# A change to a kernel

A Trainium2 kernel in raw Bass. Each change is traced through the code before it is run; then its result is given, and at the end why.

## The inputs

From the reference program:

~~~python
kernel_name = 'mk_vit_tower_d1_tok_img1024_r4_9dff96'
~~~

The reference program's inputs, by name, type and shape:

~~~text
x: float32 [64, 3, 96, 96]
L0_tok_w: float32 [256, 768]
L0_tok_b: float32 [256]
L0_tok_cls_token: float32 [256]
L0_tok_pos: float32 [37, 256]
L0_attn_time_decay: float32 [256]
L0_attn_time_first: float32 [256]
L0_attn_time_mix_k: float32 [1, 1, 256]
L0_attn_time_mix_v: float32 [1, 1, 256]
L0_attn_time_mix_r: float32 [1, 1, 256]
L0_attn_W_key: float32 [256, 256]
L0_attn_W_value: float32 [256, 256]
L0_attn_W_receptance: float32 [256, 256]
L0_attn_W_output: float32 [256, 256]
L0_ffn_gate_w: float32 [8, 256]
L0_ffn_beta: float32 [8]
L0_ffn_gate_proj_w: float32 [8, 256, 512]
L0_ffn_up_proj_w: float32 [8, 256, 512]
L0_ffn_down_proj_w: float32 [8, 512, 256]
L0_ffn_shared_gate_w: float32 [1, 256, 512]
L0_ffn_shared_up_w: float32 [1, 256, 512]
L0_ffn_shared_down_w: float32 [1, 512, 256]
~~~

## The kernel

This version passes the check below. Parts that the changes do not touch are left out, as marked.

~~~python
from contextlib import ExitStack, contextmanager
import numpy as np
import concourse.bass as bass
from concourse import mybir
ALU = mybir.AluOpType
ACT = mybir.ActivationFunctionType
AX = mybir.AxisListType
F32 = mybir.dt.float32
F32R = mybir.dt.float32r
F16 = mybir.dt.float16
I32 = mybir.dt.int32
P = 128
NB = 64
GRID = 6
PATCH = 16
NPATCH = GRID * GRID
T = NPATCH + 1
S = T + 1
N = NB * S
NT = N // P
C = 256
KC = C // P
F = 3 * PATCH * PATCH
FK = 7
FP = 116
CH = 8
CW = CH * S
NC = NB // CH
E = 8
NE = E + 1
M = 512
MC = M // P
TOPK = 2
RT = (TOPK * N) // P + E - 1
# ... lines 35 to 37 left out
NF = NT + RT
EARLY = 6
LATE_AT = 3
LATE_D_AT = 9
LARGEST_AT = (12, 24, 35)
SUM_AT = R1 + 4
EPS = 1e-5
NEG = -1e38
XSCALE = 256.0
SCALED = 14
CONSTS = 3 * P + E + NT * E + RT * E
MAGIC = 8388608.0
assert R0 % 2 == 0 and R1 % 2 == 1 and N % P == 0 and NB % CH == 0 and FK * FP >= F + T + 2 and (NT - 1) % 3 == 0 and (NT - 1) // 3 == EARLY
@contextmanager
def in_steps(engine, first, end, step):
    assert first % step == 0 and end % step == 0
    with engine.Fori(first // step, end // step) as n:
        yield n * step
def wait_apart(engine, sem, value, passed):
    engine.wait_ge(sem, value)
    engine.sem_inc(passed, 1)
class Count:
    def __init__(self, sem):
        self.sem, self.at, self.n = sem, 0, 0
    def up(self, instruction):
        instruction.then_inc(self.sem, 1)
        self.at = self.at + 1
        self.n += 1
        return self.at
def vit_block(nc, x, w_tok, w_attn, chan, w_gate, beta, w_gu, w_down, consts, out):
    ctx = ExitStack()
    with ctx:
        base = (nc.sbuf_base + 31) // 32 * 32
        ctx.enter_context(nc.sbuf_tensor("arena", [P, (nc.sbuf_top - base) // 4 - 16], F32))
        top = base + ((nc.sbuf_top - base) // 4 - 16) * 4
        where = {"at": base}
        def place(name, shape, dt, at=None):
            size = int(np.prod(shape[1:])) * (2 if dt == F16 else 4)
            size = (size + 31) // 32 * 32
            if at is None:
                at = where["at"]
                where["at"] = at + size
                assert where["at"] <= top, name
            return nc.alloc_sbuf_tensor_at(name, shape, dt, offset=at), at + size
        def sem(name):
            return ctx.enter_context(nc.semaphore(name))
        WGU, _ = place("WGU", [P, NE, 2, KC, 2, M], F16)
        WD, _ = place("WD", [P, NE, 2, MC, C], F32R)
# ... lines 86 to 88 left out
        H, h_end = place("H", [P, NT, C], F32)
# ... lines 90 to 93 left out
        XS, _ = place("XS", [P, NT, 2 * C], F16)
        CH_, _ = place("CHAN", [P, 5, KC], F32)
        UV, _ = place("UV", [P, 4, KC], F32)
        GW, _ = place("GW", [P, KC, E], F32)
        BETA, _ = place("BETA", [P, E], F32)
        AM, _ = place("AM", [P, 2], F32)
        AMALL, _ = place("AMALL", [P, 2], F32)
        SBITS, _ = place("SBITS", [P, 2], I32)
        EXPO, _ = place("EXPO", [P, 2], I32)
        INV, _ = place("INV", [P, NE, 2], I32)
        EPSH, _ = place("EPSH", [P, 2], F32)
        STAT, _ = place("STAT", [P, 3, 6], F32)
        MV, _ = place("MV", [P, 3, 2], F32)
        VE, _ = place("VE", [P, 3, 1], F32)
        RSTD, _ = place("RSTD", [P, 3, 1], F32)
        LG, _ = place("LG", [P, NT, E], F32)
        POS, _ = place("POS", [P, TOPK, NT], I32)
        CW2, _ = place("CW2", [P, TOPK, NT], F32)
        EID, _ = place("EID", [1, NF], I32)
        CONST, _ = place("CONST", [P, CONSTS], F32)
        ZERO, _ = place("ZERO", [P, 2 * C], F16)
        IDENTH, _ = place("IDENTH", [P, P], F16)
# ... lines 116 to 128 left out
        XN, a = place("XN", [P, 3, C], F32, a)
# ... lines 130 to 136 left out
        Q, _ = place("Q", [P, 1 + KC * CW], F32, ys)
        assert a <= d_late + 3 * 8192
        RAWD, a = place("RAWD", [P, 2, MC * C], F32, raw_d)
        assert a <= d_late + 3 * 8192
        RAWGU, a = place("RAWGU", [P, 2, 2 * KC * M], F32, xnt_end)
# ... lines 142 to 174 left out
        LATE_GU = [place(f"LATE_GU{n}", [P, 2 * KC * M], F32, at)[0]
                   for n, at in enumerate((gu_late + 2 * half, gu_late + 4 * half, d_late))]
        LATE_D = [place(f"LATE_D{n}", [P, MC * C], F32, d_late + at * half)[0] for n, at in enumerate((2, 4, 5))]
        BANK = [ctx.enter_context(nc.psum_tensor(f"bank{n}", [P, 512], F32)) for n in range(8)]
        XTURN = BANK[5][:, 0:C].bitcast(F16)
        xs_slot = nc.dram_tensor("xs_slot", [RT * P, 2 * C], F16, kind="Internal").ap()
        y_slot = nc.dram_tensor("y_slot", [RT * P, C], F32, kind="Internal").ap()
        IDENT = CONST[:, 0:P]
        TRI = CONST[:, P:2 * P]
        ONES = CONST[:, 2 * P:3 * P]
        REV = CONST[:, 3 * P:3 * P + E]
        RESET = CONST[:, 3 * P + E:3 * P + E + NT * E]
        TILES = CONST[0:1, 3 * P + E + NT * E:CONSTS].rearrange("p (j e) -> p j e", e=E)
        DECAY, FIRST, MIX = CH_[:, 0, :], CH_[:, 1, :], CH_[:, 2:5, :]
        Wv, Uv, UWv = UV[:, 0, :], CH_[:, 1, :], UV[:, 2, :]
        INVF = INV.bitcast(F32) if hasattr(INV, "bitcast") else INV[:, :, :].bitcast(F32)
        SCALE = SBITS[:, :].bitcast(F32)
        def flat(ap):
            return ap.rearrange("p k n -> p (k n)")
        def halves(bank, width):
            return bank[:, 0:2 * width].rearrange("p (k n) -> p k n", k=2)
        w_tok_loaded = sem("w_tok_loaded")
        x_loaded = [sem(f"x_loaded{u}") for u in range(3)]
        small_loaded = sem("small_loaded")
        raw_loaded = sem("raw_loaded")
        consts_set = sem("consts_set")
        tok_done = sem("tok_done")
        h_ready = sem("h_ready")
        var_ready = sem("var_ready")
        rstd_ready = sem("rstd_ready")
        xn_ready = sem("xn_ready")
        xn_turned = sem("xn_turned")
        xnt_ready = sem("xnt_ready")
        am_ready = sem("am_ready")
        amall_ready = sem("amall_ready")
        scale_ready = sem("scale_ready")
        high_ready = sem("high_ready")
        low_ready = sem("low_ready")
        dlow_ready = sem("dlow_ready")
        act_passed, dve_passed, pool_passed, sp_passed = (
            sem(f"{e}_passed_wait") for e in ("scalar", "vector", "gpsimd", "sync"))
        vstep = sem("vector_step")
        astep = sem("scalar_step")
        decay_ready = sem("decay_ready")
# ... lines 219 to 235 left out
        res_ready = sem("res_ready")
        xs_ready = sem("xs_ready")
# ... lines 238 to 267 left out
        def late_raw(q):
            return LATE_GU[q - EARLY][:, :], LATE_D[q - EARLY][:, :]
        def by_part(raw_gu):
            r = raw_gu.rearrange("p (g k m) -> p g k m", g=2, k=KC)
            return [r[:, g] for g in range(2)]
        block = ctx.enter_context(nc.Block())
        @block.sync
        def _(sp):
            sp.dma_start(WTOK[:, :, :], w_tok).then_inc(w_tok_loaded, 16)
            for u in range(3):
                sp.dma_start(XIN[:, u], x[u]).then_inc(x_loaded[u], 16)
            def load_raw(q):
                if not isinstance(q, int) or q >= 1:
                    sp.wait_ge(raw_loaded, 32 * q)
                sp.dma_start(RAWGU[:, bass.ds(q % 2, 1), :].rearrange("p a n -> p (a n)"),
                             w_gu[bass.ds(q, 1)].rearrange("a p n -> (a p) n")).then_inc(raw_loaded, 16)
                sp.dma_start(RAWD[:, bass.ds(q % 2, 1), :].rearrange("p a n -> p (a n)"),
                             w_down[bass.ds(q, 1)].rearrange("a p n -> (a p) n")).then_inc(raw_loaded, 16)
            def load_tiles(q):
                for u in range(3):
                    sp.wait_ge(tok_done, 3 * q + u - 2)
                    sp.dma_start(XIN[:, u], x[bass.ds(3 * q + u, 1)].rearrange("a p f n -> (a p) f n"))\
                      .then_inc(x_loaded[u], 16)
            load_raw(0)
            load_tiles(1)
            load_raw(1)
            with sp.Fori(2, EARLY) as q:
                load_tiles(q)
                wait_apart(sp, low_ready, q - 1, sp_passed)
                wait_apart(sp, dlow_ready, q - 1, sp_passed)
                load_raw(q)
            sp.wait_ge(tok_done, NT - 3)
            sp.dma_start(XIN[:, 0], x[NT - 1]).then_inc(x_loaded[0], 16)
            sp.wait_ge(consts_set, 1)
            sp.dma_start(xs_slot.rearrange("(t p) n -> p t n", p=P),
                         ZERO[:, :].rearrange("p (a n) -> p a n", a=1).broadcast_to([P, RT, 2 * C]))\
              .then_inc(zero_stored, 16)
            sp.wait_ge(y_ready, NC)
            for n in (0, 1):
                sp.dma_start(late_raw(EARLY + n)[0], w_gu[EARLY + n]).then_inc(late_gu[n], 16)
            sp.dma_start(late_raw(EARLY + 1)[1], w_down[EARLY + 1]).then_inc(late_d[1], 16)
            sp.wait_ge(xs_ready, 2 * NT)
            sp.wait_ge(xn_turned, 2 * NT)
            sp.dma_start(late_raw(NE - 1)[0], w_gu[NE - 1]).then_inc(late_gu[2], 16)
            for n in (0, 2):
                sp.dma_start(late_raw(EARLY + n)[1], w_down[EARLY + n]).then_inc(late_d[n], 16)
            def load_xr(j, u):
                if not isinstance(j, int) or j >= R0 + 2:
                    sp.wait_ge(x_turned, j - 1)
                sp.dma_start(XR[:, u], xs_slot[bass.ds((j - R0) * P, P), :]).then_inc(xr_loaded[u], 16)
            sp.wait_ge(scattered, 16 * TOPK * NT)
            load_xr(R0, 0)
            load_xr(R0 + 1, 1)
            with in_steps(sp, R0 + 2, R1 - 1, 2) as j:
                for u in range(2):
                    load_xr(j + u, u)
            load_xr(R1 - 1, 0)
            for i in range(NT):
                sp.wait_ge(out_ready, i + 1)
                sp.dma_start(out[i * P:(i + 1) * P, :], H[:, i, :]).then_inc(out_stored, 16)
            sp.wait_ge(out_stored, 16 * NT)
        @block.tensor
        def _(pe):
            def tok(i, u):
                pe.wait_ge(x_loaded[u], 16 * (i // 3 + 1))
                for f in range(FK):
                    last = nc.tensor.matmul(BANK[u][:, 0:C], XIN[:, u, f, :], WTOK[:, f, :],
                                            start=f == 0, stop=f == FK - 1)
                last.then_inc(tok_done, 1)
            def turn(i, u, count):
                pe.wait_ge(xn_ready, count + 1)
                for k in range(KC):
                    last = nc.tensor.transpose(BANK[3 + u][:, k * P:(k + 1) * P], XN[:, u, k * P:(k + 1) * P], IDENT)
                last.then_inc(xn_turned, 1)
            pe.wait_ge(w_tok_loaded, 16)
            pe.wait_ge(small_loaded, 16 * 7)
            tok(0, 0)
            with in_steps(pe, 0, NT - 1, 3) as b:
                for u in range(3):
                    tok(b + (u + 1), (u + 1) % 3)
                    turn(b + u, u, b + u)
            turn(NT - 1, (NT - 1) % 3, NT - 1)
            def kvr(c):
                pe.wait_ge(xnt_ready, NT)
                for o in range(3):
                    pe.wait_ge(mixed, 3 * c + o + 1)
                    if not isinstance(c, int):
                        pe.wait_ge(kvr_copied, 3 * c)
                    for m in range(KC):
                        for k in range(KC):
                            last = nc.tensor.matmul(BANK[2 * o + m][:, 0:CW], WA[:, o, k, m * P:(m + 1) * P],
                                                    XM[:, o, k, :], start=k == 0, stop=k == KC - 1)
                    last.then_inc(kvr_done, 1)
            kvr(0)
            with pe.Fori(1, NC) as c:
                kvr(c)
            def wo(i, u):
                pe.wait_ge(ys_ready, i + 1)
                for k in range(KC):
                    last = nc.tensor.matmul(BANK[u][:, 0:C], YS[:, u, k, :], WA[:, 3, k, :], start=k == 0, stop=k == KC - 1)
                last.then_inc(wo_done, 1)
            def gate(i, u):
                pe.wait_ge(xt3_ready, i + 1)
                if not isinstance(i, int) or i >= 1:
                    pe.wait_ge(logits_ready, i)
                for k in range(KC):
                    last = nc.tensor.matmul(BANK[6][:, 0:E], XT3[:, u, k, :], GW[:, k, :], start=k == 0, stop=k == KC - 1)
                last.then_inc(gate_done, 1)
# ... lines 376 to 379 left out
            def token_tiles(b):
                for u in range(3):
                    wo(b + (u + 2), (u + 2) % 3)
                    turn(b + (u + 1), (u + 1) % 3, b + (NT + u + 1))
                    gate(b + u, u)
# ... lines 385 to 393 left out
            def turn_x(j, u, shared):
                if shared:
                    pe.wait_ge(xs_ready, 2 * NT)
                    x = XS[:, bass.ds(j if not isinstance(j, int) or j < R0 else j - RT, 1), :]\
                        .rearrange("p a n -> p (a n)")
# ... lines 399 to 419 left out
            def turn_hidden(j, u):
                pe.wait_ge(hid_ready, j + 1)
                if not isinstance(j, int) or j >= 1:
                    pe.wait_ge(hlo_ready, j)
                for m in range(MC):
                    last = nc.tensor.transpose(BANK[4][:, m * P:(m + 1) * P], ACTV[:, u, m * P:(m + 1) * P], IDENT)
                last.then_inc(ht_done, 1)
            def down(j, u, e):
                pe.wait_ge(hlo_ready, j + 1)
                if not isinstance(j, int) or j >= 2:
                    pe.wait_ge(y_copied, j - 1)
                n = 0
                for m in range(MC):
                    for hid, wh in ((HHI, 0), (HHI, 1), (HLO, 0)):
                        w = WD[:, bass.ds(e, 1), wh, m, :].rearrange("p a n -> p (a n)")
                        last = nc.tensor.matmul(BANK[6 + u][:, 0:C], hid[:, u, m, :], w,
                                                start=n == 0, stop=n == 3 * MC - 1)
                        n += 1
                last.then_inc(down_done, 1)
            pe.wait_ge(logits_ready, NT)
            pe.wait_ge(ident_ready, 1)
            pe.wait_ge(low_ready, 1)
            pe.wait_ge(dlow_ready, 1)
            def feed(j, u, e, e2, turn_next):
                gate_up(j, u, e)
                if turn_next is not None:
                    turn_x(j + 1, 1 - u, turn_next)
                turn_hidden(j - 1, 1 - u)
                down(j - 2, u, e2)
            def chosen_expert(j):
                return pe.value_load(EID[0:1, bass.ds(j, 1)], min_val=0, max_val=NE - 1)
            SHARED, ROUTED_NEXT = True, False
# ... lines 452 to 469 left out
            pe.wait_ge(eid_ready, 1)
            pe.wait_ge(low_ready, NE)
            feed(R0, 0, chosen_expert(R0), 0, ROUTED_NEXT)
            feed(R0 + 1, 1, chosen_expert(R0 + 1), 0, ROUTED_NEXT)
            pe.wait_ge(dlow_ready, NE)
            with in_steps(pe, R0 + 2, R1 - 1, 2) as j:
                for u in range(2):
                    feed(j + u, u, chosen_expert(j + u), chosen_expert(j + (u - 2)), ROUTED_NEXT)
            for j in (R1 - 1, R1, R1 + 1, R1 + 2):
                feed(j, j % 2, chosen_expert(j) if j < R1 else 0, chosen_expert(j - 2) if j < R1 + 2 else 0, SHARED)
            for j in range(R1 + 3, NF - 1):
                feed(j, j % 2, 0, 0, SHARED)
            feed(NF - 1, 1, 0, 0, None)
            turn_hidden(NF - 1, 1)
            down(NF - 2, 0, 0)
            down(NF - 1, 1, 0)
        @block.scalar
        def _(act):
            for dst, src in ((CONST, consts), (CH_, chan), (GW, w_gate), (BETA, beta)):
                act.dma_start(dst[tuple(slice(None) for _ in dst.shape)], src).then_inc(small_loaded, 16)
            for o in range(0, 3):
                n = (0, 2, 3, 4)
                act.dma_start(WA[:, n[o]:n[o + 1]], w_attn[:, n[o]:n[o + 1]]).then_inc(small_loaded, 16)
            step = Count(astep)
            act.wait_ge(small_loaded, 16 * 7)
            nc.scalar.activation(UV[:, 1, :], DECAY, ACT.Exp).then_inc(decay_ready, 1)
            def copy_h(i, u):
                act.wait_ge(tok_done, i + 1)
                nc.scalar.activation(H[:, bass.ds(i, 1), :].rearrange("p a n -> p (a n)"), BANK[u][:, 0:C], ACT.Copy)\
                  .then_inc(h_ready, 1)
            def copy_xnt(i, u):
                act.wait_ge(xn_turned, i + 1)
                nc.scalar.activation(XNT[:, :, bass.ds(i * P + 1, P)], halves(BANK[3 + u], P), ACT.Copy)\
                  .then_inc(xnt_ready, 1)
            def high_gu(q, gu):
                act.wait_ge(scale_ready, q + 1)
                for g in range(2):
                    nc.scalar.activation(WGU[:, bass.ds(q, 1), g, :, 0, :].rearrange("p a k m -> p (a k) m"),
                                         gu[g], ACT.Copy, scale=SCALE[:, g:g + 1]).then_inc(high_ready, 1)
            def high_d(q, raw):
                nc.scalar.activation(WD[:, bass.ds(q, 1), 0].rearrange("p a m n -> p (a m n)"), raw, ACT.Copy)\
                  .then_inc(high_ready, 1)
            def raw_gu(q):
                r = RAWGU[:, bass.ds(q % 2, 1), :].rearrange("p a (g k m) -> p (a g) k m", g=2, k=KC)
                return [r[:, g] for g in range(2)]
            copy_h(0, 0)
            with in_steps(act, 0, NT - 1, 3) as b:
                for u in range(3):
                    copy_h(b + (u + 1), (u + 1) % 3)
                    copy_xnt(b + u, u)
                q = b // 3
                high_gu(q, raw_gu(q))
                high_d(q, RAWD[:, bass.ds(q % 2, 1), :].rearrange("p a n -> p (a n)"))
            copy_xnt(NT - 1, (NT - 1) % 3)
            def copy_kvr(c):
                s = c % 2
                act.wait_ge(kvr_done, 3 * c + 1)
                if not isinstance(c, int):
                    act.wait_ge(args_ready, 4 * c)
                for m in range(KC):
                    i = nc.scalar.activation(KS[:, m, :], BANK[m][:, 0:CW], ACT.Copy)
                i.then_inc(kvr_copied, 1)
                act.wait_ge(kvr_done, 3 * c + 2)
                for m in range(KC):
                    i = nc.scalar.activation(VS[:, bass.ds(s, 1), m, :].rearrange("p a n -> p (a n)"),
                                             BANK[2 + m][:, 0:CW], ACT.Copy)
                i.then_inc(kvr_copied, 1)
                act.wait_ge(kvr_done, 3 * c + 3)
                for m in range(KC):
                    nc.scalar.activation(RN[:, bass.ds(s, 1), m, :].rearrange("p a n -> p (a n)"),
                                         BANK[4 + m][:, 0:CW], ACT.Relu, scale=-1.0)
                for m in range(KC):
                    i = nc.scalar.activation(RE[:, bass.ds(s, 1), m, :].rearrange("p a n -> p (a n)"),
                                             BANK[4 + m][:, 0:CW], ACT.Abs)
                i.then_inc(kvr_copied, 1)
                wait_apart(act, kvr_copied, 3 * c + 3, act_passed)
                re = RE[:, bass.ds(s, 1)].rearrange("p a k n -> p (a k n)")
                step.up(nc.scalar.activation(re, re, ACT.Exp, scale=-1.0))
            def exps(c):
                for n, scale in enumerate((1.0, -1.0, -1.0, 1.0)):
                    act.wait_ge(args_ready, 4 * c + n + 1)
                    nc.scalar.activation(flat(AE[:, n]), flat(AE[:, n]), ACT.Exp, scale=scale).then_inc(exps_ready, 1)
            def ratio(c):
                act.wait_ge(den_ready, c + 1)
                nc.scalar.activation(flat(DEN[:, :, :]), flat(DEN[:, :, :]), ACT.Ln).then_inc(ln_ready, 1)
                act.wait_ge(s_ready, c + 1)
                nc.scalar.activation(flat(DEN[:, :, :]), flat(DEN[:, :, :]), ACT.Exp, scale=-1.0).then_inc(e_ready, 1)
# ... lines 557 to 564 left out
            def copy_ys(i, u):
                act.wait_ge(y_ready, NC)
                nc.scalar.activation(YS[:, u], XNT[:, :, bass.ds(i * P + 1, P)], ACT.Copy).then_inc(ys_ready, 1)
            def copy_xt3(i, u):
                act.wait_ge(xn_turned, i + (NT + 1))
                nc.scalar.activation(XT3[:, u], halves(BANK[3 + u], P), ACT.Copy).then_inc(xt3_ready, 1)
            def copy_logits(i):
                act.wait_ge(gate_done, i + 1)
                nc.scalar.activation(LG[:, bass.ds(i, 1), :].rearrange("p a n -> p (a n)"), BANK[6][:, 0:E], ACT.Copy)\
                  .then_inc(logits_ready, 1)
# ... lines 575 to 590 left out
            def silu(j, u, e):
                act.wait_ge(g_done, j + 1)
                if not isinstance(j, int) or j >= 2:
                    act.wait_ge(ht_done, j - 1)
                nc.scalar.activation(ACTV[:, u], BANK[u][:, :], ACT.Silu,
                                     scale=INVF[:, bass.ds(e, 1), 0]).then_inc(silu_ready, 1)
            def hidden_high(j, u):
                act.wait_ge(ht_done, j + 1)
                if not isinstance(j, int) or j >= 2:
                    act.wait_ge(down_done, j - 1)
                nc.scalar.activation(HHI[:, u].rearrange("p m n -> p (m n)"), BANK[4][:, :], ACT.Copy)\
                  .then_inc(hhi_ready, 1)
            def store_y(j, u):
                act.wait_ge(y_copied, j + 1)
                act.dma_start(y_slot[bass.ds((j - R0) * P, P), :], Y[:, u]).then_inc(y_stored[u], 16)
            def feed(j, u, e, store):
                silu(j, u, e)
                hidden_high(j - 1, 1 - u)
                if store:
                    store_y(j - 2, u)
            def chosen_expert(j):
                return act.value_load(EID[0:1, bass.ds(j, 1)], min_val=0, max_val=NE - 1)
# ... lines 613 to 615 left out
            for j in range(1, R0):
# ... lines 617 to 620 left out
                if j == LATE_D_AT:
                    for n in range(NE - EARLY):
                        act.wait_ge(late_d[n], 16)
                        if n == 0:
                            act.wait_ge(low_ready, NE)
                        else:
                            act.wait_ge(dlow_ready, EARLY + n)
                        high_d(EARLY + n, late_raw(EARLY + n)[1])
            act.wait_ge(eid_ready, 1)
# ... lines 630 to 635 left out
            feed(R1 + 2, 1, 0, False)
            with in_steps(act, R1 + 3, NF, 2) as j:
                for u in range(2):
                    feed(j + u, u, 0, False)
            hidden_high(NF - 1, 1)
        @block.vector
        def _(dve):
            step = Count(vstep)
            def then(mark):
                dve.wait_ge(vstep, mark)
            def after(instruction):
                then(step.up(instruction))
            step.up(nc.vector.memset(XNT[:, :, 0:1], 0.0))
            step.up(nc.vector.memset(W38[:, :, :], 0.0))
            step.up(nc.vector.memset(EID[:, :], 0))
            nc.vector.memset(EPSH[:, 1:2], -0.5).then_inc(var_ready, 1)
            dve.wait_ge(decay_ready, 1)
            after(nc.vector.tensor_scalar(Wv, UV[:, 1, :], -1.0, None, ALU.mult))
            step.up(nc.vector.tensor_tensor(UWv, Uv, Wv, ALU.add))
            for k in range(KC):
                after(nc.vector.tensor_scalar(W38[:, k, :], W38[:, k, :], Wv[:, k:k + 1], None, ALU.add))
            after(nc.vector.memset(W38[:, :, :].rearrange("p k (b s) -> p k b s", s=S)[:, :, :, 0], 2 * NEG))
            def norm(i, u, count):
                h = H[:, bass.ds(i, 1), :].rearrange("p a n -> p (a n)")
                wait_apart(dve, vstep, step.up(nc.vector.bn_stats(STAT[:, u], h)), dve_passed)
                after(nc.vector.bn_aggr(MV[:, u], STAT[:, u]))
                nc.vector.tensor_scalar(VE[:, u], MV[:, u, 1:2], EPS, None, ALU.add).then_inc(var_ready, 1)
                dve.wait_ge(rstd_ready, count + 1)
                nc.vector.tensor_scalar(XN[:, u], h, MV[:, u, 0:1], RSTD[:, u], ALU.subtract, ALU.mult)\
                  .then_inc(xn_ready, 1)
            def largest(q, gu):
                nc.vector.tensor_reduce(AM[:, :], gu, AX.X, ALU.max,
                                        apply_absolute_value=True).then_inc(am_ready, 1)
            def scales(q):
                dve.wait_ge(amall_ready, q + 1)
                after(nc.vector.tensor_scalar(EXPO[:, :], AMALL[:, :].bitcast(I32), 0x7F800000, None, ALU.bitwise_and))
                inv = INV[:, bass.ds(q, 1), :].rearrange("p a n -> p (a n)")
                after(nc.vector.tensor_scalar(inv, EXPO[:, :], float(30 << 23), float((SCALED + 8) << 23),
                                              ALU.max, ALU.subtract))
                nc.vector.tensor_scalar(SBITS[:, :], inv, -1.0, float(246 << 23), ALU.mult, ALU.add)\
                  .then_inc(scale_ready, 1)
            def split_low(q, gu, high):
                dve.wait_ge(scale_ready, q + 1)
                for g in range(2):
                    dve.wait_ge(high_ready, high + (g + 1))
                    w = WGU[:, bass.ds(q, 1), g].rearrange("p a k h m -> p (a k) h m")
                    last = nc.vector.scalar_tensor_tensor(w[:, :, 1], gu[g], SCALE[:, g:g + 1], w[:, :, 0],
                                                          ALU.mult, ALU.subtract)
                last.then_inc(low_ready, 1)
            def raw_gu(q):
                r = RAWGU[:, bass.ds(q % 2, 1), :].rearrange("p a (g k m) -> p (a g) k m", g=2, k=KC)
                return [r[:, g] for g in range(2)]
            start, per = step.at, 6
            with in_steps(dve, 0, NT - 1, 3) as b:
                q = b // 3
                step.at = start + q * (3 * 2 + 2)
                n0 = step.n
                dve.wait_ge(h_ready, b + 1)
                norm(b, 0, b)
                dve.wait_ge(raw_loaded, 32 * q + 32)
                largest(q, RAWGU[:, bass.ds(q % 2, 1), :].rearrange("p a (g n) -> p (a g) n", g=2))
                dve.wait_ge(h_ready, b + 2)
                norm(b + 1, 1, b + 1)
                scales(q)
                dve.wait_ge(h_ready, b + 3)
                norm(b + 2, 2, b + 2)
                split_low(q, raw_gu(q), 3 * q)
                assert step.n - n0 == 8
            step.at = start + EARLY * 8
            dve.wait_ge(h_ready, NT)
            norm(NT - 1, 0, NT - 1)
            nc.vector.tensor_copy(IDENTH[:, :], IDENT).then_inc(ident_ready, 1)
            dve.wait_ge(dlow_ready, EARLY)
            step.up(nc.vector.memset(O[:, 0:1], NEG))
            step.up(nc.vector.memset(PB[:, 0:1], 0.0))
            after(nc.vector.memset(Q[:, 0:1], 0.0))
            dve.wait_ge(xnt_ready, NT)
            dve.wait_ge(tok_done, NT)
            def mix(c):
                dve.wait_ge(diff_ready, c + 1)
                xx = XNT[:, :, bass.ds(c * CW, CW)]
                for o in range(3):
                    if not isinstance(c, int) or c >= 1:
                        dve.wait_ge(kvr_done, 3 * c - 2 + o)
                    for k in range(KC):
                        i = nc.vector.scalar_tensor_tensor(XM[:, o, k, :], D[:, k, :], MIX[:, o, k:k + 1], xx[:, k, :],
                                                           ALU.mult, ALU.add)
                    i.then_inc(mixed, 1)
            def scan_max(c):
                dve.wait_ge(kvr_copied, 3 * c + 1)
                after(nc.vector.memset(KS[:, :, :].rearrange("p k (b s) -> p k b s", s=S)[:, :, :, 0], NEG))
                after(nc.vector.tensor_tensor_scan(O[:, 1:], flat(W38[:, :, :]), flat(KS[:, :, :]), NEG, ALU.add, ALU.max))
                if not isinstance(c, int) or c >= 1:
                    dve.wait_ge(bv_ready, c)
                for k in range(KC):
# ... lines 731 to 734 left out
                for n, op in ((0, ALU.min), (1, ALU.max)):
                    for k in range(KC):
                        i = nc.vector.tensor_scalar(AE[:, n, k, :], AE[:, 3, k, :], UWv[:, k:k + 1], 0.0, ALU.add, op)
                    i.then_inc(args_ready, 1)
                nc.vector.tensor_scalar(flat(AE[:, 2]), flat(AE[:, 3]), 0.0, None, ALU.max).then_inc(args_ready, 1)
                dve.wait_ge(args_ready, 4 * c + 3)
                nc.vector.tensor_scalar(flat(AE[:, 3]), flat(AE[:, 3]), 0.0, None, ALU.min).then_inc(args_ready, 1)
            def scan_sums(c):
                dve.wait_ge(exps_ready, 4 * c + 2)
                a2, b2, bb, aa = (flat(AE[:, n]) for n in range(4))
                step.up(nc.vector.tensor_tensor_scan(Q[:, 1:], a2, b2, 0.0, ALU.mult, ALU.add))
                q_mark = step.at
                dve.wait_ge(kvr_copied, 3 * c + 2)
                vs = VS[:, bass.ds(c % 2, 1)].rearrange("p a k n -> p (a k n)")
                step.up(nc.vector.tensor_tensor(b2, b2, vs, ALU.mult))
                bv_mark = step.at
                dve.wait_ge(exps_ready, 4 * c + 4)
                then(q_mark)
                step.up(nc.vector.tensor_tensor(flat(DEN[:, :, :]), aa, Q[:, 0:KC * CW], ALU.mult))
                d_mark = step.at
                then(bv_mark)
                after(nc.vector.tensor_tensor_scan(PB[:, 1:], a2, b2, 0.0, ALU.mult, ALU.add))
                if not isinstance(c, int) or c >= 1:
                    dve.wait_ge(num_ready, c)
                nc.vector.tensor_tensor(flat(T1[:, :, :]), aa, PB[:, 0:KC * CW], ALU.mult).then_inc(t1_ready, 1)
                after(nc.vector.tensor_tensor(flat(DEN[:, :, :]), flat(DEN[:, :, :]), bb, ALU.add))
                dve.wait_ge(astep, c + 1)
                nc.vector.scalar_tensor_tensor(flat(DEN[:, :, :]), RE[:, bass.ds(c % 2, 1)].rearrange("p a k n -> p (a k n)"),
                                               1.0, flat(DEN[:, :, :]), ALU.add, ALU.mult).then_inc(den_ready, 1)
            def finish(c):
                dve.wait_ge(e_ready, c + 1)
                dve.wait_ge(num_ready, c + 1)
                nc.vector.tensor_tensor(XNT[:, :, bass.ds(c * CW + 1, CW)], NUM[:, :, :], DEN[:, :, :], ALU.mult)\
                  .then_inc(y_ready, 1)
            PER = 9
# ... lines 770 to 775 left out
            assert step.n - n0 == PER, step.n - n0
            with dve.Fori(1, NC - 1) as c:
                step.at = start + PER * c
                scan_max(c)
                mix(c + 1)
                finish(c - 1)
                scan_sums(c)
            step.at = start + PER * (NC - 1)
            scan_max(NC - 1)
            finish(NC - 2)
            scan_sums(NC - 1)
            finish(NC - 1)
            def tile_out(i, u):
                dve.wait_ge(wo_done, i + 1)
                h = H[:, bass.ds(i, 1), :].rearrange("p a n -> p (a n)")
                nc.vector.tensor_tensor(h, BANK[u][:, 0:C], h, ALU.add).then_inc(res_ready, 1)
                wait_apart(dve, res_ready, i + 1, dve_passed)
                norm(i, u, i + NT)
                dve.wait_ge(xn_ready, i + NT + 1)
                xs = XS[:, bass.ds(i, 1), :].rearrange("p a (h n) -> p (a h) n", h=2)
                nc.vector.tensor_scalar(xs[:, 0], XN[:, u], XSCALE, None, ALU.mult).then_inc(xs_ready, 1)
                dve.wait_ge(xs_ready, 2 * i + 1)
                nc.vector.scalar_tensor_tensor(xs[:, 1], XN[:, u], XSCALE, xs[:, 0], ALU.mult, ALU.subtract)\
                  .then_inc(xs_ready, 1)
            start = step.at
            with in_steps(dve, 0, NT - 1, 3) as b:
                for u in range(3):
                    step.at = start + b * 2 + 2 * u
                    tile_out(b + u, u)
            step.at = start + 2 * (NT - 1)
            tile_out(NT - 1, 0)
            def copy_xt(j, u):
                dve.wait_ge(x_turned, j + 1)
                if not isinstance(j, int) or j >= 2:
                    dve.wait_ge(u_done, j - 1)
                nc.vector.tensor_copy(XT[:, u].rearrange("p k n -> p (k n)"), XTURN).then_inc(xt_ready, 1)
            def hidden(j, u, e):
                dve.wait_ge(silu_ready, j + 1)
                dve.wait_ge(u_done, j + 1)
                nc.vector.scalar_tensor_tensor(ACTV[:, u], BANK[2 + u][:, :], INVF[:, bass.ds(e, 1), 1], ACTV[:, u],
                                               ALU.mult, ALU.mult).then_inc(hid_ready, 1)
            def hidden_low(j, u):
                dve.wait_ge(hhi_ready, j + 1)
                nc.vector.tensor_tensor(HLO[:, u].rearrange("p m n -> p (m n)"), BANK[4][:, :],
                                        HHI[:, u].rearrange("p m n -> p (m n)"), ALU.subtract).then_inc(hlo_ready, 1)
            copy_xt(0, 0)
            copy_xt(1, 1)
            dve.wait_ge(logits_ready, NT)
            rev = REV.rearrange("p (a e) -> p a e", a=1).broadcast_to(R8)
            def over_e(ap):
                return ap.rearrange("p (t a) -> p t a", a=1).broadcast_to(R8)
            after(nc.vector.tensor_tensor(LB[:, :, :], LG[:, :, :],
                                          BETA[:, :].rearrange("p (a e) -> p a e", a=1).broadcast_to(R8), ALU.add))
            for w in range(TOPK):
# ... lines 830 to 834 left out
                if w == 0:
                    after(nc.vector.scalar_tensor_tensor(LB[:, :, :], OH[:, 0], NEG, LB[:, :, :], ALU.mult, ALU.add))
            nc.vector.tensor_tensor(LB[:, :, :], OH[:, 0], OH[:, 1], ALU.add).then_inc(chosen, 1)
            for w in range(TOPK):
                after(nc.vector.tensor_tensor(EQ[:, :, :], OH[:, w], LG[:, :, :], ALU.mult))
# ... lines 840 to 844 left out
            def late_down_low(q):
                dve.wait_ge(high_ready, 2 * NE + q + 1)
                nc.vector.tensor_tensor(WD[:, q, 1].rearrange("p m n -> p (m n)"), late_raw(q)[1],
                                        WD[:, q, 0].rearrange("p m n -> p (m n)").bitcast(F32), ALU.subtract)\
                  .then_inc(dlow_ready, 1)
            def add_y(j, u):
                dve.wait_ge(down_done, j + 1)
                i = j if j < R0 else j - RT
                nc.vector.tensor_tensor(H[:, i], BANK[6 + u][:, 0:C], H[:, i], ALU.add).then_inc(y_copied, 1)
            def copy_y(j, u):
                dve.wait_ge(down_done, j + 1)
                if not isinstance(j, int) or j >= R0 + 2:
                    dve.wait_ge(y_stored[u], 8 * (j - R0 - u))
                nc.vector.tensor_copy(Y[:, u], BANK[6 + u][:, 0:C]).then_inc(y_copied, 1)
            def feed(j, u, e, out_y, copy_next=True):
                hidden(j, u, e)
                if copy_next:
                    copy_xt(j + 1, 1 - u)
                hidden_low(j - 1, 1 - u)
                out_y(j - 2, u)
# ... lines 865 to 879 left out
            after(nc.vector.tensor_reduce(EIDF[:, :], GE[:, :, 0:E - 1], AX.X, ALU.add))
            nc.vector.tensor_scalar(EID[:, R0:R1], EIDF[:, :], 1.0, None, ALU.add).then_inc(eid_ready, 1)
            after(nc.vector.tensor_scalar(TIL[:, 2], TIL[:, 2], float(P), None, ALU.mult))
            after(nc.vector.tensor_tensor(INC[:, :, :], INC[:, :, :], TOT[:, :, :], ALU.subtract))
# ... lines 884 to 917 left out
            def add_routed(first, end):
                for w in range(TOPK):
                    for i in range(first, end):
                        if w == 0:
                            dve.wait_ge(gathered[i], 16 * TOPK)
                            dve.wait_ge(y_copied, i + 1 if i < SH0 else i + RT + 1)
                        done = nc.vector.scalar_tensor_tensor(H[:, i], ROUTED[:, w, i], CW2[:, w, i:i + 1],
                                                              H[:, i], ALU.mult, ALU.add)
# ... lines 926 to 929 left out
                    if w == 0:
                        dve.wait_ge(summed, mark.n)
            dve.wait_ge(coef_ready, 1)
            at = 0
# ... lines 934 to 944 left out
                at += 2
        @block.gpsimd
        def _(pool):
            nc.gpsimd.memset(ZERO[:, :], 0.0).then_inc(consts_set, 1)
            def inv_sqrt(u, count):
                pool.wait_ge(var_ready, count + 2)
                nc.gpsimd.tensor_tensor(RSTD[:, u], VE[:, u], EPSH[:, 1:2], ALU.pow).then_inc(rstd_ready, 1)
            def all_largest(q):
                wait_apart(pool, am_ready, q + 1, pool_passed)
                nc.gpsimd.partition_all_reduce(AMALL[:, :], AM[:, :], P,
                                               bass.bass_isa.ReduceOp.max).then_inc(amall_ready, 1)
            def split_down_low(q, raw):
                pool.wait_ge(high_ready, 3 * q + 3)
                w = WD[:, bass.ds(q, 1)].rearrange("p a h m n -> p (a h) (m n)")
                nc.gpsimd.tensor_tensor(w[:, 1], raw, w[:, 0].bitcast(F32), ALU.subtract).then_inc(dlow_ready, 1)
            with in_steps(pool, 0, NT - 1, 3) as b:
                q = b // 3
                inv_sqrt(0, b)
                all_largest(q)
                inv_sqrt(1, b + 1)
                inv_sqrt(2, b + 2)
                split_down_low(q, RAWD[:, bass.ds(q % 2, 1), :].rearrange("p a n -> p (a n)"))
            inv_sqrt(0, NT - 1)
            pool.wait_ge(xnt_ready, NT)
            def diff(c):
                if not isinstance(c, int) or c >= 1:
                    pool.wait_ge(mixed, 3 * c)
                nc.gpsimd.tensor_tensor(D[:, :, :], XNT[:, :, bass.ds(c * CW + 1, CW)], XNT[:, :, bass.ds(c * CW, CW)],
                                        ALU.subtract).then_inc(diff_ready, 1)
            def numerator(c):
                pool.wait_ge(exps_ready, 4 * c + 3)
                pool.wait_ge(kvr_copied, 3 * c + 2)
                if not isinstance(c, int) or c >= 1:
                    pool.wait_ge(y_ready, c)
                vs = VS[:, bass.ds(c % 2, 1)].rearrange("p a k n -> p (a k n)")
                nc.gpsimd.tensor_tensor(flat(NUM[:, :, :]), flat(AE[:, 2]), vs, ALU.mult).then_inc(bv_ready, 1)
                pool.wait_ge(bv_ready, c + 1)
                pool.wait_ge(t1_ready, c + 1)
                nc.gpsimd.tensor_tensor(flat(NUM[:, :, :]), flat(NUM[:, :, :]), flat(T1[:, :, :]), ALU.add)\
                  .then_inc(num_ready, 1)
                pool.wait_ge(ln_ready, c + 1)
                nc.gpsimd.tensor_tensor(flat(DEN[:, :, :]), flat(DEN[:, :, :]),
                                        RN[:, bass.ds(c % 2, 1)].rearrange("p a k n -> p (a k n)"), ALU.add)\
                  .then_inc(s_ready, 1)
            pool.wait_ge(tok_done, NT)
            diff(0)
            diff(1)
# ... lines 992 to 1001 left out
            inv_sqrt(0, 2 * NT - 1)
            pool.wait_ge(zero_stored, 16)
            for n, (w, i) in enumerate((w, i) for w in range(TOPK) for i in range(NT)):
                pool.wait_ge(pos_ready, w + 1)
                if n in LARGEST_AT:
                    all_largest(EARLY + LARGEST_AT.index(n))
                nc.gpsimd.indirect_dma_start(
                    out=xs_slot, out_offset=bass.IndirectOffsetOnAxis(ap=POS[:, w, i:i + 1], axis=0),
                    in_=XS[:, i, :], in_offset=None).then_inc(scattered, 16)
            pool.wait_ge(scattered, 16 * TOPK * NT)
            for u in range(2):
                pool.wait_ge(y_stored[u], 16 * len(range(R0 + u, R1, 2)))
            for i in range(NT):
                for w in range(TOPK):
# ... lines 1016 to 1018 left out
_ORDER = ("x", "w_tok", "w_attn", "chan", "w_gate", "beta", "w_gu", "w_down", "consts")
def build(nc, arrays):
    aps = [nc.dram_tensor(f"in_{n}", arrays[n].shape, mybir.dt.from_np(arrays[n].dtype), kind="ExternalInput").ap()
           for n in _ORDER]
    out = nc.dram_tensor("out_0", (N, C), F32, kind="ExternalOutput").ap()
    vit_block(nc, *aps, out)
def shape_constants():
    c = np.zeros((P, CONSTS), np.float32)
    c[:, 0:P] = np.eye(P)
    c[:, P:2 * P] = np.triu(np.ones((P, P)), 1)
    c[:, 2 * P:3 * P] = 1.0
    c[:, 3 * P:3 * P + E] = E - np.arange(E)
    c[:, 3 * P + E:3 * P + E + NT * E] = np.arange(NT * E) % NT != 0
    c[:, 3 * P + E + NT * E:] = np.repeat(np.arange(RT), E)
    return c
# ... lines 1034 to 1050 left out
    def by_partition(a, *tail):
        a = np.asarray(a)
        return a.reshape(-1, P, *a.shape[1:]).swapaxes(0, 1)
# ... lines 1054 to 1072 left out
def kernel(**inputs):
    import concourse.bacc as bacc
    from concourse.bass_utils import run_bass_kernel_spmd as run
    arrays = lay_out(**inputs)
    nc = bacc.Bacc("TRN2", target_bir_lowering=False, num_devices=1)
    build(nc, arrays)
    r = run(nc, [{f"in_{n}": a for n, a in arrays.items()}], core_ids=[0])
    return r.results[0]["out_0"].reshape(NB, S, C)[:, 1:]
~~~

## The check

Each version is built for the chip and then run in the instruction-level simulator with its race detector on. The run must end, and the outputs must be finite and agree with the reference within bounds. A version can fail by a data race, a semaphore race, a deadlock, NaN or inf, wrong values, a read of memory that it has not written, or a refusal by the build. The simulator fills memory that was never written with NaN and refuses most reads of bytes that still belong to an earlier tile. The race detector takes semaphore waits and drains, with what follows from them, as order. Queue order serves between TensorE's matmuls and transposes, except in the row-tile case below; on another engine it does not order a compute instruction's write after an earlier compute instruction's read, whatever the distance. It also counts as data races, when nothing orders them, two engines on one PSUM bank and 32-partition quadrant, reads included; two matmuls from different row tiles of one tiling mode into one bank and quadrant; and two Pool instructions in which different Q7 cores both read or both write the same 16 partitions, the cores being counted from each operand's start partition. A wait on an engine's compute instruction covers its earlier compute instructions. Most reads of SBUF or PSUM bytes last written under another tensor's name are refused, padding included.

## Change 1, to the kernel above

~~~diff
--- before.py
+++ after.py
@@ -195,6 +195,7 @@
             return bank[:, 0:2 * width].rearrange("p (k n) -> p k n", k=2)
         w_tok_loaded = sem("w_tok_loaded")
         x_loaded = [sem(f"x_loaded{u}") for u in range(3)]
+        consts_loaded = sem("consts_loaded")
         small_loaded = sem("small_loaded")
         raw_loaded = sem("raw_loaded")
         consts_set = sem("consts_set")
@@ -340,13 +341,18 @@
                     last = nc.tensor.transpose(BANK[3 + u][:, k * P:(k + 1) * P], XN[:, u, k * P:(k + 1) * P], IDENT)
                 last.then_inc(xn_turned, 1)
             pe.wait_ge(w_tok_loaded, 16)
-            pe.wait_ge(small_loaded, 16 * 7)
             tok(0, 0)
-            with in_steps(pe, 0, NT - 1, 3) as b:
+            tok(1, 1)
+            pe.wait_ge(consts_loaded, 16 * 4)
+            with in_steps(pe, 0, NT - 4, 3) as b:
                 for u in range(3):
-                    tok(b + (u + 1), (u + 1) % 3)
+                    tok(b + (u + 2), (u + 2) % 3)
                     turn(b + u, u, b + u)
-            turn(NT - 1, (NT - 1) % 3, NT - 1)
+            for i in range(NT - 4, NT):
+                if i + 2 < NT:
+                    tok(i + 2, (i + 2) % 3)
+                turn(i, i % 3, i)
+            pe.wait_ge(small_loaded, 16 * 3)
             def kvr(c):
                 pe.wait_ge(xnt_ready, NT)
                 for o in range(3):
@@ -486,12 +492,12 @@
         @block.scalar
         def _(act):
             for dst, src in ((CONST, consts), (CH_, chan), (GW, w_gate), (BETA, beta)):
-                act.dma_start(dst[tuple(slice(None) for _ in dst.shape)], src).then_inc(small_loaded, 16)
+                act.dma_start(dst[tuple(slice(None) for _ in dst.shape)], src).then_inc(consts_loaded, 16)
             for o in range(0, 3):
                 n = (0, 2, 3, 4)
                 act.dma_start(WA[:, n[o]:n[o + 1]], w_attn[:, n[o]:n[o + 1]]).then_inc(small_loaded, 16)
             step = Count(astep)
-            act.wait_ge(small_loaded, 16 * 7)
+            act.wait_ge(consts_loaded, 16 * 4)
             nc.scalar.activation(UV[:, 1, :], DECAY, ACT.Exp).then_inc(decay_ready, 1)
             def copy_h(i, u):
                 act.wait_ge(tok_done, i + 1)
@@ -512,14 +518,22 @@
             def raw_gu(q):
                 r = RAWGU[:, bass.ds(q % 2, 1), :].rearrange("p a (g k m) -> p (a g) k m", g=2, k=KC)
                 return [r[:, g] for g in range(2)]
+            def first_tiles(b):
+                q = b // 3
+                for u in range(3):
+                    if not isinstance(b, int) or b + u + 2 < NT:
+                        copy_h(b + (u + 2), (u + 2) % 3)
+                    copy_xnt(b + u, u)
+                    if u == 0:
+                        wait_apart(act, raw_loaded, 32 * q + 32, act_passed)
+                        high_d(q, RAWD[:, bass.ds(q % 2, 1), :].rearrange("p a n -> p (a n)"))
+                    if u == 1:
+                        high_gu(q, raw_gu(q))
             copy_h(0, 0)
-            with in_steps(act, 0, NT - 1, 3) as b:
-                for u in range(3):
-                    copy_h(b + (u + 1), (u + 1) % 3)
-                    copy_xnt(b + u, u)
-                q = b // 3
-                high_gu(q, raw_gu(q))
-                high_d(q, RAWD[:, bass.ds(q % 2, 1), :].rearrange("p a n -> p (a n)"))
+            copy_h(1, 1)
+            with in_steps(act, 0, NT - 4, 3) as b:
+                first_tiles(b)
+            first_tiles(NT - 4)
             copy_xnt(NT - 1, (NT - 1) % 3)
             def copy_kvr(c):
                 s = c % 2
@@ -655,13 +669,19 @@
             for k in range(KC):
                 after(nc.vector.tensor_scalar(W38[:, k, :], W38[:, k, :], Wv[:, k:k + 1], None, ALU.add))
             after(nc.vector.memset(W38[:, :, :].rearrange("p k (b s) -> p k b s", s=S)[:, :, :, 0], 2 * NEG))
-            def norm(i, u, count):
-                h = H[:, bass.ds(i, 1), :].rearrange("p a n -> p (a n)")
-                wait_apart(dve, vstep, step.up(nc.vector.bn_stats(STAT[:, u], h)), dve_passed)
-                after(nc.vector.bn_aggr(MV[:, u], STAT[:, u]))
+            def tile_of(i):
+                return H[:, bass.ds(i, 1), :].rearrange("p a n -> p (a n)")
+            def stats(i, u):
+                return step.up(nc.vector.bn_stats(STAT[:, u], tile_of(i)))
+            def variance(u, mark):
+                wait_apart(dve, vstep, mark, dve_passed)
+                return step.up(nc.vector.bn_aggr(MV[:, u], STAT[:, u]))
+            def var_eps(u, mark):
+                then(mark)
                 nc.vector.tensor_scalar(VE[:, u], MV[:, u, 1:2], EPS, None, ALU.add).then_inc(var_ready, 1)
+            def affine(i, u, count):
                 dve.wait_ge(rstd_ready, count + 1)
-                nc.vector.tensor_scalar(XN[:, u], h, MV[:, u, 0:1], RSTD[:, u], ALU.subtract, ALU.mult)\
+                nc.vector.tensor_scalar(XN[:, u], tile_of(i), MV[:, u, 0:1], RSTD[:, u], ALU.subtract, ALU.mult)\
                   .then_inc(xn_ready, 1)
             def largest(q, gu):
                 nc.vector.tensor_reduce(AM[:, :], gu, AX.X, ALU.max,
@@ -685,25 +705,29 @@
             def raw_gu(q):
                 r = RAWGU[:, bass.ds(q % 2, 1), :].rearrange("p a (g k m) -> p (a g) k m", g=2, k=KC)
                 return [r[:, g] for g in range(2)]
-            start, per = step.at, 6
+            dve.wait_ge(h_ready, 1)
+            var_eps(0, variance(0, stats(0, 0)))
+            start = step.at
             with in_steps(dve, 0, NT - 1, 3) as b:
                 q = b // 3
-                step.at = start + q * (3 * 2 + 2)
+                step.at = start + q * 8
                 n0 = step.n
-                dve.wait_ge(h_ready, b + 1)
-                norm(b, 0, b)
-                dve.wait_ge(raw_loaded, 32 * q + 32)
-                largest(q, RAWGU[:, bass.ds(q % 2, 1), :].rearrange("p a (g n) -> p (a g) n", g=2))
-                dve.wait_ge(h_ready, b + 2)
-                norm(b + 1, 1, b + 1)
-                scales(q)
-                dve.wait_ge(h_ready, b + 3)
-                norm(b + 2, 2, b + 2)
-                split_low(q, raw_gu(q), 3 * q)
+                for u in range(3):
+                    n = (u + 1) % 3
+                    dve.wait_ge(h_ready, b + (u + 2))
+                    mark = stats(b + (u + 1), n)
+                    affine(b + u, u, b + u)
+                    var_eps(n, variance(n, mark))
+                    if u == 0:
+                        wait_apart(dve, raw_loaded, 32 * q + 32, dve_passed)
+                        largest(q, RAWGU[:, bass.ds(q % 2, 1), :].rearrange("p a (g n) -> p (a g) n", g=2))
+                    if u == 1:
+                        scales(q)
+                    if u == 2:
+                        split_low(q, raw_gu(q), 3 * q + 1)
                 assert step.n - n0 == 8
             step.at = start + EARLY * 8
-            dve.wait_ge(h_ready, NT)
-            norm(NT - 1, 0, NT - 1)
+            affine(NT - 1, 0, NT - 1)
             nc.vector.tensor_copy(IDENTH[:, :], IDENT).then_inc(ident_ready, 1)
             dve.wait_ge(dlow_ready, EARLY)
             step.up(nc.vector.memset(O[:, 0:1], NEG))
@@ -785,25 +809,39 @@
             finish(NC - 2)
             scan_sums(NC - 1)
             finish(NC - 1)
-            def tile_out(i, u):
+            def residual(i, u):
                 dve.wait_ge(wo_done, i + 1)
-                h = H[:, bass.ds(i, 1), :].rearrange("p a n -> p (a n)")
-                nc.vector.tensor_tensor(h, BANK[u][:, 0:C], h, ALU.add).then_inc(res_ready, 1)
+                nc.vector.tensor_tensor(tile_of(i), BANK[u][:, 0:C], tile_of(i), ALU.add).then_inc(res_ready, 1)
+            def out_stats(i, u):
                 wait_apart(dve, res_ready, i + 1, dve_passed)
-                norm(i, u, i + NT)
-                dve.wait_ge(xn_ready, i + NT + 1)
+                return stats(i, u)
+            def parts(i, u, part):
                 xs = XS[:, bass.ds(i, 1), :].rearrange("p a (h n) -> p (a h) n", h=2)
-                nc.vector.tensor_scalar(xs[:, 0], XN[:, u], XSCALE, None, ALU.mult).then_inc(xs_ready, 1)
-                dve.wait_ge(xs_ready, 2 * i + 1)
-                nc.vector.scalar_tensor_tensor(xs[:, 1], XN[:, u], XSCALE, xs[:, 0], ALU.mult, ALU.subtract)\
-                  .then_inc(xs_ready, 1)
+                if part == 0:
+                    dve.wait_ge(xn_ready, i + NT + 1)
+                    nc.vector.tensor_scalar(xs[:, 0], XN[:, u], XSCALE, None, ALU.mult).then_inc(xs_ready, 1)
+                else:
+                    dve.wait_ge(xs_ready, 2 * i + 1)
+                    nc.vector.scalar_tensor_tensor(xs[:, 1], XN[:, u], XSCALE, xs[:, 0], ALU.mult, ALU.subtract)\
+                      .then_inc(xs_ready, 1)
+            residual(0, 0)
+            var_eps(0, variance(0, out_stats(0, 0)))
             start = step.at
             with in_steps(dve, 0, NT - 1, 3) as b:
                 for u in range(3):
                     step.at = start + b * 2 + 2 * u
-                    tile_out(b + u, u)
+                    n = (u + 1) % 3
+                    residual(b + (u + 1), n)
+                    affine(b + u, u, b + (NT + u))
+                    mark = out_stats(b + (u + 1), n)
+                    parts(b + u, u, 0)
+                    mark = variance(n, mark)
+                    parts(b + u, u, 1)
+                    var_eps(n, mark)
             step.at = start + 2 * (NT - 1)
-            tile_out(NT - 1, 0)
+            affine(NT - 1, 0, 2 * NT - 1)
+            parts(NT - 1, 0, 0)
+            parts(NT - 1, 0, 1)
             def copy_xt(j, u):
                 dve.wait_ge(x_turned, j + 1)
                 if not isinstance(j, int) or j >= 2:
@@ -954,17 +992,17 @@
                 nc.gpsimd.partition_all_reduce(AMALL[:, :], AM[:, :], P,
                                                bass.bass_isa.ReduceOp.max).then_inc(amall_ready, 1)
             def split_down_low(q, raw):
-                pool.wait_ge(high_ready, 3 * q + 3)
+                pool.wait_ge(high_ready, 3 * q + 1)
                 w = WD[:, bass.ds(q, 1)].rearrange("p a h m n -> p (a h) (m n)")
                 nc.gpsimd.tensor_tensor(w[:, 1], raw, w[:, 0].bitcast(F32), ALU.subtract).then_inc(dlow_ready, 1)
+            inv_sqrt(0, 0)
             with in_steps(pool, 0, NT - 1, 3) as b:
                 q = b // 3
-                inv_sqrt(0, b)
+                inv_sqrt(1, b + 1)
                 all_largest(q)
-                inv_sqrt(1, b + 1)
                 inv_sqrt(2, b + 2)
                 split_down_low(q, RAWD[:, bass.ds(q % 2, 1), :].rearrange("p a n -> p (a n)"))
-            inv_sqrt(0, NT - 1)
+                inv_sqrt(0, b + 3)
             pool.wait_ge(xnt_ready, NT)
             def diff(c):
                 if not isinstance(c, int) or c >= 1:
~~~

### Trace

1. The diff in order.
- A new semaphore `consts_loaded`.
- PE: `tok` runs two tiles ahead of `turn`. The loop ends at NT-4, a static tail follows, and the `small_loaded` wait (now 48) moves behind the turns. Touches BANK[0..5], XIN, XN, WA.
- ACT: CONST, CH_, GW and BETA now count on `consts_loaded`. `copy_h` runs two ahead, `high_d` comes before `high_gu`, and a `raw_loaded` wait is new.
- DVE: `norm` is split into `stats`, `variance`, `var_eps`, `affine`. The loop is skewed by one tile; `split_low` gets 3q+1.
- DVE second phase: `tile_out` is split and skewed. Touches H, BANK[0..2], STAT, MV, VE, XN, XS.
- Pool: `inv_sqrt` order is shifted, and `split_down_low` waits for 3q+1.

2. Constants: S = 38, N = 2432, NT = 19, NC = 8, EARLY = 6. PE does tok 0, tok 1, then b = 0..12: tok 2..16 and turn 0..14. The tail i = 15..18 gives tok 17 (bank 2), turn 15, tok 18 (bank 0), turn 16, 17, 18. Every tile occurs once, and 15 % 3 == 0 satisfies `in_steps`.

3. Constants loading. Could IDENT be read early? `pe.wait_ge(consts_loaded, 16 * 4)` precedes the first turn, and four DMAs give exactly 64. ACT waits for the same 64 before `Exp`. DVE sees CH_, BETA and CONST through `decay_ready`. WA's three DMAs give 48, awaited by PE before `kvr(0)`, the first printed reader. Both waits ask for their semaphore's full total, so no partial mix of DMA increments satisfies them.

4. Can tok(i+2) overwrite a bank that ACT still reads? Bank (i+2)%3 last held tile i-1. PE has passed turn(i-1), which waited `xn_ready >= i`; affine(i-1) followed `h_ready >= i+1`. So copy_h(i-1) is complete. Trip one: tok 3 follows turn 0, and copy_h(0) is covered. Last: tok 18 follows turn 15, and copy_h(15) is covered.

5. BANK[3+u]: turn(i) against copy_xnt(i-3). affine(i) follows `h_ready >= i+2`, which is copy_h(i+1). ACT runs copy_xnt(i-2) before that copy. For i = 18, `h_ready` 19 is copy_h(18), issued after copy_xnt(15). Exactly the needed tile is covered.

6. XN[:, u]: affine(i) against turn(i-3). copy_h(i+1) needed tok(i+1), which follows turn(i-2). For affine(18), tok(18) follows turn(15). Closed at the edge too.

7. The DVE small buffers. Queue order does not cover a DVE write after a DVE read. bn_aggr(i) overwrites MV read by affine(i-3). `wait_apart(dve, vstep, mark, dve_passed)` waits on stats(i), issued after affine(i-2), so the old read is covered. STAT of i-3 was read by a bn_aggr awaited in `var_eps`. VE[u] was read by Pool for i-3; affine(i-1)'s `rstd_ready` wait covers it. RSTD[u] is rewritten only after `var_ready` of var_eps(i), issued after affine(i-1). VE 1 and VE 2 are fresh on the first trip.

8. vstep arithmetic. The prologue takes two steps before `start`. A trip takes three stats, three aggregates and two in `scales`, which is 8; the base is start + 8q, and the tail is start + 48. Each mark is waited before the next trip, and all increments come from DVE.

9. The `high_ready` order. ACT emits high_d(q) -> 3q+1, then high_gu -> 3q+2 and 3q+3. `split_down_low` waits 3q+1. `split_low` with high = 3q+1 waits 3q+2 and 3q+3. For q = 5 the total is 18, as before, so `2 * NE + q + 1` in `late_down_low` still means 25 for q = 6 after six late gate/up increments.

10. Does high_d read RAWD before its load? It waits `raw_loaded >= 32q+32`. SP issues load q+1 only after `raw_loaded` reaches 32(q+1), so later increments cannot fill the count. Buffer reuse: load_raw(q) needs `low_ready` and `dlow_ready` at q-1. These cover split_low(q-2), with high_gu(q-2), and split_down_low(q-2), with high_d(q-2). Pool's weaker wait no longer covers high_gu, but `low_ready` does.

11. Deadlock, phase one, trip b. DVE: affine(b) needs inv_sqrt(b), done at the previous trip's end. `largest` needs raw q. Pool: inv_sqrt(b+1), all_largest, inv_sqrt(b+2), split, inv_sqrt(b+3). DVE gives var b+1, am, var b+2 and var b+3 in that order. affine(b+2) needs only inv_sqrt(b+2), ahead of the split. The split needs high_d, which ACT does at u=0 after copy_xnt(b). ACT's high_gu at u=1 needs `scales`, after affine(b+1); that needs h_ready b+3, namely copy_h(b+2) from u=0. DVE's u=2 wait b+4 is met by copy_h(b+3), ahead of high_gu. No cycle.

12. SP: load_tiles(q) waits at most `tok_done` 3q, tok(3q-1), which depends on affine(3q-4) in trip q-2, hence raw q-2 only. load_raw(q) then waits split_low(q-2), needing h_ready 3q-2. Tile 18 is loaded after tok 15. In the last trip ACT does copy_h(17), copy_h(18), and the guard skips 19; DVE's last wait is 19. It ends.

13. Leaving phase one: inv_sqrt(18) no longer implies that split_low(5) is done, since var_eps(18) precedes it. Might Pool or PE overwrite RAWGU space? Pool waits `xnt_ready` NT, which needs turn(18) and affine(18), issued after split_low(5). That chain also covers Pool's own split, through rstd 19. DVE's `dlow_ready` wait covers high_d(5), and its own `high_ready` wait covers high_gu(5).

14. Phase two. Order for i: residual(i+1), affine(i), stats(i+1), parts(i,0), bn_aggr(i+1), parts(i,1), var_eps(i+1). residual(i+1) needs wo(i+1). PE's printed pattern puts wo(b+u+2) before turn(b+u+1), so wo(i+1) precedes turn(i). The prologue is in left-out lines, and so is Pool's second-phase loop; the printed pattern is consistent with wo 0, wo 1, turn 0.

15. Hazards there. wo(i+2) into residual(i-1)'s bank follows turn(i) and affine(i): covered. XN[u], affine(i): wo(i+1) follows turn(i-1), and parts(i-3) is covered by out_stats(i)'s `res_ready` wait, since residual(i) is issued after parts(i-2). `parts` waits `xn_ready` i+20 and `xs_ready` 2i+1. The stats read of H follows `res_ready`. vstep is 2 per tile, final start + 36. The tail uses rstd 38. `xs_ready` totals 38, as SP and PE expect.

16. SCALE, AM and AMALL reuse. SBITS is rewritten by scales(q+1) after split_low(q)'s waits on ACT, and a vstep wait separates DVE's own read. AM is rewritten after `amall_ready`. AMALL is rewritten after largest(q+1), which follows scales(q). No new operand form or dtype appears; values are the same arithmetic.

17. Weighing: no fault was found. The riskiest access is turn(18) into BANK[3] and affine(18) into XN[0], closed by `dve.wait_ge(h_ready, b + (u + 2))` at 19. The remaining doubt is the left-out PE prologue of phase two. The forecast is a pass.

Verdict before the run: it passes the check (chance of passing: 85 in 100).

### Result

The version failed with a data race.

~~~text
RaceCondition: Single-core race (core 0)
WRITE(PB_95) without proper synchronization with prior op READ(RAWGU_91) which is DVE instruction #120, but this WRITE is only synchronized with DVE instructions through #118.
Prior Instruction I-2960 : DVE TensorScalarPtr out=[dt.float16@WGU_49_set:R[DVE_tmp_2958][[36864, 128], [1024, 2], [1, 512]]] in=[dt.float32@RAWGU_91_set:R[DVE_tmp_2965][[4096, 128], [1, 1024]], dt.float32@SBITS_60_set+1:[[2, 128], [1, 1]], dt.float16@WGU_49_set:R[DVE_tmp_2971][[36864, 128], [1024, 2], [1, 512]]] op0=AluOpType.mult reverse0=False op1=AluOpType.subtract reverse1=False apply_transpose=False is_tensor_scalar_addr=False is_scalar_tensor_tensor=True is_tensor_tensor_scan=False negate_second_output=False  update:S[low_ready]++1
Current Instruction I-2980 : DVE Memset out=[dt.float32@PB_95_set:[[609, 128], [1, 1]]] mode=Const constant=0  update:S[vector_step]++1
~~~

## Trying a fix

`memset(PB[:, 0:1], 0.0)` writes bytes of RAWGU while DVE instruction #120 may still read them. Twelve DVE instructions precede the loop and each trip issues 18, so #120 is the second half (`SBITS+1`) of `split_low(5)`, and #118 is `var_eps(18)`. The wait `rstd_ready` 19 in `affine(NT - 1, ...)` reaches Pool's `inv_sqrt(18)`, hence only #118. `dlow_ready` covers Pool's work and ACT's `high_d`, not #119 or #120. Formerly `norm(NT - 1, 0, NT - 1)` followed `split_low(5)`, and its `vstep` waits covered it; the change left only `affine` there. A repair can order the memset of `PB` after `affine(18)` or `split_low(5)`. Moving the existing `xnt_ready` wait ahead also covers the last turns, which the two-ahead `copy_h` no longer covers as far. The second-phase tail keeps its `xs_ready` 37 wait.

~~~diff
--- before.py
+++ after.py
@@ -731,9 +731,9 @@
             nc.vector.tensor_copy(IDENTH[:, :], IDENT).then_inc(ident_ready, 1)
             dve.wait_ge(dlow_ready, EARLY)
+            dve.wait_ge(xnt_ready, NT)
+            dve.wait_ge(tok_done, NT)
             step.up(nc.vector.memset(O[:, 0:1], NEG))
             step.up(nc.vector.memset(PB[:, 0:1], 0.0))
             after(nc.vector.memset(Q[:, 0:1], 0.0))
-            dve.wait_ge(xnt_ready, NT)
-            dve.wait_ge(tok_done, NT)
             def mix(c):
                 dve.wait_ge(diff_ready, c + 1)
~~~

`xnt_ready` 19 follows turn(18), which waited for `xn_ready` 19 from affine(18), issued after `split_low(5)`. All three memsets therefore follow #120. No count changes, since the same waits and steps remain. No deadlock arises: nothing that produces `xnt_ready` or `tok_done` needs a memset. The remaining risk is a second fault in the skewed second phase, whose PE prologue and Pool loop lie partly in left-out lines. Chance of passing: 85 in 100.

The patched version passed the check.

The run bears out the cause and the reorder: with both waits ahead of the three memsets the race is gone and the check passes; the patched version was not run on a chip. The patch cures the fault but adds more order than the reported race needs: the memsets now also wait for the last turns, their ACT copies and `affine(NT - 1, ...)`, while a wait for `low_ready` 6 would reach #120 by itself. Whether the memsets touch bytes that the last turns read depends on placements in left-out lines. The skewed pipeline stays whole.

## Why change 1 failed

The deciding rule is the check's: on DVE, queue order does not order a write after an earlier read. Before the change, the `vstep` waits of the last `norm` stood between that read and the memsets.

Likely only the checker objects: the Trainium skill's "VectorE: DVE Perf Modes" measures same-engine read-after-write, a different hazard, and finds one intervening DVE op enough. On a chip: not run.

The trace in hindsight. Step 13 went wrong. It saw that "inv_sqrt(18) no longer implies that split_low(5) is done" and then asked only whether "Pool or PE" might overwrite the `RAWGU` space. DVE's own memsets of `O`, `PB` and `Q` were not asked about. It closed with `dlow_ready` for `high_d(5)` and `high_ready` for `high_gu(5)`, which are ACT's reads; `split_low(5)`'s own read had no wait behind it ahead of the memsets.

Step 7 had already stated that queue order does not cover a DVE write after a DVE read, but applied it to the small buffers only.

The xnt chain of step 13 is sound for Pool but came too late for these writes; the patched version puts the memsets behind it. Step 17's finding of no fault, and its choice of riskiest access, therefore fall.

To carry over. When a software-pipelining change moves an engine's statistics ahead of its last bulk read, list every wait the removed tail gave, and check that engine's own next writes into reused bytes as well as those of other engines.
